# A change to a kernel

A Trainium2 kernel in raw Bass. Each change is traced through the code before it is run; then its result is given, and at the end why.

## The inputs

From the reference program:

~~~python
kernel_name = 'mk_decoder_postln_d1_seqx_r8_d112e0'
~~~

The reference program's inputs, by name, type and shape:

~~~text
x: float32 [4, 256, 128]
ctx_1024: float32 [4, 256, 128]
mask_BxSxS2_if1: int32 [4, 256, 256]
L0_attn_Wq: float32 [128, 128]
L0_attn_Wk: float32 [128, 128]
L0_attn_Wv: float32 [128, 128]
L0_attn_Wo: float32 [128, 128]
L0_attn_b_o: float32 [128]
L0_attn_rel_k_emb: float32 [65, 8]
L0_attn_rel_v_emb: float32 [65, 8]
L0_xattn_Wq: float32 [128, 128]
L0_xattn_bq: float32 [128]
L0_xattn_Wk: float32 [128, 128]
L0_xattn_bk: float32 [128]
L0_xattn_Wv: float32 [128, 128]
L0_xattn_bv: float32 [128]
L0_xattn_Wo: float32 [128, 128]
L0_xattn_bo: float32 [128]
L0_ffn_w1_w: float32 [512, 128]
L0_ffn_w1_s: float32 [512]
L0_ffn_w2_w: float32 [512, 128]
L0_ffn_w2_s: float32 [512]
L0_ffn_h1_w: float32 [512, 512]
L0_ffn_h1_s: float32 [512]
L0_ffn_h2_w: float32 [512, 512]
L0_ffn_h2_s: float32 [512]
L0_ffn_w3_w: float32 [128, 512]
L0_ffn_w3_s: float32 [128]
~~~

## The kernel

This version passes the check below.

~~~python
from contextlib import ExitStack
import concourse.bass as bass
from concourse import mybir
F32 = mybir.dt.float32
BF16 = mybir.dt.bfloat16
I32 = mybir.dt.int32
ALU = mybir.AluOpType
ACT = mybir.ActivationFunctionType
AX = mybir.AxisListType
P = 128
B, S, D = 4, 256, 128
H, DK = 16, 8
G, K4 = 4, 4
PAIRS = H // 2
STACK = [(0, 0), (0, 1), (0, 2), (1, 0), (1, 1), (2, 0)]
SHIFT = len(STACK) * DK
WIDE = 128
TOK = B * S
NT = TOK // P
HID = 512
NO = HID // P
MAX_REL = 32
NREL = 2 * MAX_REL + 1
BLK = 64
WIN = [0, 32, 96, 128]
VWIN = WIN + [(w + P) % S for w in WIN]
EPS = 1e-5
NEG = -1.0e9
HALO = 384
BH = B * H
VC = DK + 1
HI, MID, LO = range(P, P + 3)
def build(nc, x, xT, ctxT, mask, consts, ones, wqT, wkT, wvT, woT, b_o, relk, relv, relv_far,
          xwq, xbq, xwk, xbk, xwv, xbv, xwo, xbo,
          w1, s1, w2, s2, h1, hs, h2, w3, s3, out):
    with ExitStack() as ctx:
        def sb(name, shape, dt=F32, stack=ctx):
            return stack.enter_context(nc.sbuf_tensor(name, shape, dt))
        def sem(name):
            return ctx.enter_context(nc.semaphore(name))
        ps = ctx.enter_context(nc.psum_tensor("ps", [P, 8, 512], F32))
        con = sb("con", [P, P + 8])
        ident = con[:, 0:P]
        x_nat = sb("x_nat", [P, NT, D])
        ctx_sb = sb("ctx_sb", [P, TOK])
        wo_sb = sb("wo_sb", [P, D])
        xw_sb = sb("xw_sb", [P, 4, D])
        rows = sb("rows", [P, 4, D])
        cols = sb("cols", [P, 2 + 4 * NO])
        near = sb("near", [P, S, BH])
        rv = sb("rv", [P, P * DK + WIDE - 2 * DK])
        pvs = sb("pvs", [P, 2, BH, VC])
        half_pow = sb("half_pow", [P, NT])
        mv = sb("mv", [P, 3, NT, 2])
        rstd = sb("rstd", [P, 3, NT])
        stats = sb("stats", [P, NT, 6])
        early = ExitStack()
        xT_sb = sb("xT_sb", [P, B, HALO], stack=early)
        wv_sb = sb("wv_sb", [P, D], stack=early)
        table = sb("table", [P, 2 * P], BF16, stack=early)
        rvfar = sb("rvfar", [P, 4, DK], stack=early)
        q_st = sb("q_st", [P, PAIRS, 2, B, S], BF16, stack=early)
        k_st = sb("k_st", [P, PAIRS, B, 2 * S], BF16, stack=early)
        V_RUN = 2 * B * 2 * H * 2 * VC
        vw = sb("vw", [P, V_RUN + WIDE - 2 * VC], stack=early)
        vw_at = vw[:, 0:V_RUN].rearrange("p (b s f h e d) -> p b s f h e d", b=B, s=2, f=2, h=H, e=2)
        mq = sb("mq", [P, 2, B, H], stack=early)
        mr = sb("mr", [P, 2, B, H], stack=early)
        negm = sb("negm", [P, 2, B, H], stack=early)
        negm_left = sb("negm_left", [P, 2, B, H], stack=early)
        negm_bf = sb("negm_bf", [P, 2, 2, B, H], BF16, stack=early)
        negm_st = sb("negm_st", [P, 2, B, 3 * H], stack=early)
        mt = sb("mt", [3 * H, B, S], BF16, stack=early)
        with ExitStack() as projecting:
            wq_sb = sb("wq_sb", [P, D], stack=projecting)
            wk_sb = sb("wk_sb", [P, D], stack=projecting)
            relraw = sb("relraw", [P, 2 * P], stack=projecting)
            cut_bf = sb("cut_bf", [P, 2, 2 * P], BF16, stack=projecting)
            q_part = sb("q_part", [P, 2, 3, 512], BF16, stack=projecting)
            k_part = sb("k_part", [P, 2, 3, 2, 2, S], BF16, stack=projecting)
        far = sb("far", [P, 2, 512], stack=early)
        early.close()
        mask_sb = sb("mask_sb", [P, NT, S], I32)
        w1_sb = sb("w1_sb", [P, HID])
        w2_sb = sb("w2_sb", [P, HID])
        h1_sb = sb("h1_sb", [P, NO, HID])
        h2_sb = sb("h2_sb", [P, NO, HID])
        w3_sb = sb("w3_sb", [P, NO, D])
        rvo = sb("rvo", [BH, S, DK])
        lsum = sb("lsum", [P, 2, BH])
        num = sb("num", [P, 2, BH, DK])
        catt = sb("catt", [P, 2, BH, DK])
        cattT = sb("cattT", [P, TOK])
        y = sb("y", [P, NT, D])
        xb = sb("xb", [P, NT, D])
        xn = sb("xn", [P, 3, NT, D])
        xnT = sb("xnT", [P, 2, TOK])
        qT = sb("qT", [P, TOK])
        kT = sb("kT", [P, TOK])
        v_nat = sb("v_nat", [P, NT, D])
        keep = sb("keep", [P, NT, S])
        pen = sb("pen", [P, NT, S])
        sc = sb("sc", [P, NT, S])
        smax = sb("smax", [P, NT])
        ssum = sb("ssum", [P, NT])
        srec = sb("srec", [P, NT])
        silu = sb("silu", [P, 2, 512])
        flat = near[:, :, :].rearrange("p i m -> p (i m)")
        full, left = (flat[:, n * 3072:(n + 1) * 3072].rearrange("p (f w t) -> p f w t", f=2, w=3) for n in range(2))
        cut = flat[:, 2 * 3072:2 * 3072 + 5 * 2 * P].rearrange("p (n u) -> p n u", n=5)
        hid = flat[:, 0:3 * NO * TOK].rearrange("p (l o t) -> p l o t", l=3, o=NO)
        rest = 3 * NO * TOK
        pT = flat[:, rest:rest + 2 * TOK].rearrange("p (t j i) -> p t j i", t=NT, j=2)
        cT = flat[:, rest + 2 * TOK:rest + 3 * TOK]
        q_way = nc.dram_tensor("q_way", [len(STACK), D, TOK], BF16, kind="Internal").ap()
        k_way = nc.dram_tensor("k_way", [len(STACK), D, 2 * TOK], BF16, kind="Internal").ap()
        m_way = nc.dram_tensor("m_way", [B, 3, 2, PAIRS, S], BF16, kind="Internal").ap()
        ld_first, ld_mid, ld_late = sem("ld_first"), sem("ld_mid"), sem("ld_late")
        ld_weights = sem("ld_weights")
        proj_ready, full_done, parts_done = sem("proj_ready"), sem("full_done"), sem("parts_done")
        ones_placed, zeros_set = sem("ones_placed"), sem("zeros_set")
        parts_out = [sem(f"parts_out{n}") for n in range(2)]
        stacked = [sem(f"stacked{n}") for n in range(2)]
        dve_step = sem("dve_step")
        ones_set, v_ready = sem("ones_set"), sem("v_ready")
        v_copied = [sem("v_copied_win"), sem("v_copied_far")]
        table_done = sem("table_done")
        rel_ready, rel_copied = sem("rel_ready"), sem("rel_copied")
        nat_ready, nat_read = sem("nat_ready"), sem("nat_read")
        dist_ready, dist_read = sem("dist_ready"), sem("dist_read")
        negm_done, negm_turned, negm_copied = sem("negm_done"), sem("negm_turned"), sem("negm_copied")
        shift_out = [sem(f"shift_out{b}") for b in range(B)]
        shift_placed = [sem(f"shift_placed{b}") for b in range(B)]
        near_ready, far_ready, near_added = sem("near_ready"), sem("far_ready"), sem("near_added")
        exp_near, exp_far = sem("exp_near"), sem("exp_far")
        pv_done, pv_ready, pv_copied = sem("pv_done"), sem("pv_ready"), sem("pv_copied")
        relv_ready, relv_even, relv_odd = sem("relv_ready"), sem("relv_even"), sem("relv_odd")
        relv_turned, catt_done = sem("relv_turned"), sem("catt_done")
        cattT_ready, cattT_copied = sem("cattT_ready"), sem("cattT_copied")
        kT_ready, kT_copied = sem("kT_ready"), sem("kT_copied")
        xv_ready, xv_copied = sem("xv_ready"), sem("xv_copied")
        att_ready, ln_var, ln_rstd = sem("att_ready"), sem("ln_var"), sem("ln_rstd")
        y_done, pool_step = sem("y_done"), sem("pool_step")
        xn_done, xnT_ready, xnT_copied = sem("xn_done"), sem("xnT_ready"), sem("xnT_copied")
        qT_ready, qT_copied = sem("qT_ready"), sem("qT_copied")
        xs_ready, xs_max, xs_exp, xs_norm = sem("xs_ready"), sem("xs_max"), sem("xs_exp"), sem("xs_norm")
        xs_masked = sem("xs_masked")
        pT_ready, pT_copied = sem("pT_ready"), sem("pT_copied")
        cT_ready, cT_copied = sem("cT_ready"), sem("cT_copied")
        gate_ready, silu_done, gate_done = sem("gate_ready"), sem("silu_done"), sem("gate_done")
        mid1_ready, mid1_done = sem("mid1_ready"), sem("mid1_done")
        mid2_ready, mid2_done = sem("mid2_ready"), sem("mid2_done")
        ffn_ready, stored = sem("ffn_ready"), sem("stored")
        N_FIRST, N_MID, N_LATE, N_WEIGHTS = 5, 5, 14, 6
        Q_WAYS = 6
        def heads_of(near, b, half, g):
            return near[:, half * P:(half + 1) * P, :].rearrange("p i (h b) -> p b h i", b=B)[
                :, b, K4 * g:K4 * g + K4, :]
        def units():
            for q in range(B * 2 * G):
                yield q, q // 8, q // G % 2, q % G
        block = ctx.enter_context(nc.Block())
        @block.sync
        def _(sp):
            for dst, src in ((xT_sb, xT), (wq_sb, wqT), (wk_sb, wkT), (con, consts), (relraw, relk)):
                sp.dma_start(dst[:], src).then_inc(ld_first, 16)
            for side in range(2):
                r = side * BLK + SHIFT
                sp.dma_start(k_st[r:(side + 1) * BLK].rearrange("p a b j -> p (a b j)"),
                             ones.partition_broadcast(BLK - SHIFT)).then_inc(ones_placed, 16)
            for dst, src in ((wv_sb[:], wvT), (wo_sb[:], woT),
                             (x_nat[:], x.rearrange("(t p) d -> p t d", p=P)), (rvfar[:], relv_far)):
                sp.dma_start(dst, src).then_inc(ld_mid, 16)
            slide = bass.AP(relv.tensor, 0, [[DK, P], [1, P * DK + WIDE - 2 * DK]])
            sp.dma_start(rv[:], slide).then_inc(ld_mid, 16)
            for half in range(2):
                sp.wait_ge(parts_done, 3 * (half + 1))
                for p, (qp, kp) in enumerate(STACK):
                    sp.dma_start(q_way[p, :, half * 512:(half + 1) * 512],
                                 q_part[:, half, qp, :]).then_inc(parts_out[half], 16)
                    sp.dma_start(k_way[p, :, half * 1024:(half + 1) * 1024],
                                 k_part[:, half, kp].rearrange("p b s j -> p (b s j)")).then_inc(parts_out[half], 16)
                if half == 0:
                    sp.wait_ge(zeros_set, 1)
                sp.wait_ge(parts_out[half], 16 * 2 * Q_WAYS)
                for e in range(2):
                    for p in range(len(STACK)):
                        r = slice(e * BLK + p * DK, e * BLK + (p + 1) * DK)
                        sp.dma_start(q_st[r, :, e, 2 * half:2 * half + 2, :].rearrange("p a b i -> p a (b i)"),
                                     q_way[p].rearrange("(a e d) t -> e d a t", e=2, d=DK)
                                     [e, :, :, half * 512:(half + 1) * 512]).then_inc(stacked[half], 16)
                        sp.dma_start(k_st[r, :, 2 * half:2 * half + 2, :].rearrange("p a b i -> p a (b i)"),
                                     k_way[p].rearrange("(a e d) t -> e d a t", e=2, d=DK)
                                     [e, :, :, half * 1024:(half + 1) * 1024]).then_inc(stacked[half], 16)
            late = ((ctx_sb[:], ctxT), (xw_sb[:, 0, :], xwq), (xw_sb[:, 1, :], xwk), (xw_sb[:, 2, :], xwv),
                    (xw_sb[:, 3, :], xwo),
                    (rows[:, 0, :], b_o.partition_broadcast(P)), (rows[:, 1, :], xbv.partition_broadcast(P)),
                    (rows[:, 2, :], xbo.partition_broadcast(P)), (rows[:, 3, :], s3.partition_broadcast(P)),
                    (cols[:, 0:1], xbq), (cols[:, 1:2], xbk),
                    (cols[:, 2:2 + NO], s1), (cols[:, 2 + NO:2 + 2 * NO], s2),
                    (cols[:, 2 + 2 * NO:2 + 4 * NO], hs))
            for dst, src in late:
                sp.dma_start(dst, src).then_inc(ld_late, 16)
            for b in range(B):
                sp.wait_ge(negm_copied, b + 1)
                sp.dma_start(m_way[b].rearrange("m e a i -> (m e a) i"), mt[:, b, :]).then_inc(shift_out[b], 16)
                sp.wait_ge(shift_out[b], 16)
                for e in range(2):
                    r = e * BLK + SHIFT
                    sp.dma_start(q_st[r:r + 3, :, e, b, :], m_way[b, :, e]).then_inc(shift_placed[b], 16)
            sp.wait_ge(pv_done, 4 * 8)
            for dst, src in ((mask_sb[:], mask.rearrange("(t p) j -> p t j", p=P)), (w1_sb[:], w1), (w2_sb[:], w2),
                             (h1_sb[:], h1.rearrange("(k p) o -> p k o", p=P)),
                             (h2_sb[:], h2.rearrange("(k p) o -> p k o", p=P)),
                             (w3_sb[:], w3.rearrange("(k p) o -> p k o", p=P))):
                sp.dma_start(dst, src).then_inc(ld_weights, 16)
            sp.wait_ge(xn_done, 3 * NT)
            sp.dma_start(out.rearrange("(t p) d -> p t d", p=P), xn[:, 2]).then_inc(stored, 16)
            sp.wait_ge(stored, 16)
        @block.tensor
        def _(pe):
            mm, turn = nc.tensor.matmul, nc.tensor.transpose
            pe.wait_ge(ld_first, 16 * N_FIRST)
            for n in range(4):
                mm(ps[:, n, :], (wq_sb, wk_sb)[n % 2][:], xT_sb[:, n // 2 * 2:n // 2 * 2 + 2, 0:S],
                   start=True, stop=True).then_inc(proj_ready, 1)
            pe.wait_ge(ld_mid, 16 * N_MID)
            for n in range(2 * B):
                b, side = n // 2, n % 2
                if n >= 2:
                    pe.wait_ge(v_copied[side], n // 2)
                for w in range(4):
                    j0 = VWIN[4 * side + w]
                    last = mm(ps[:, 4 + n % 2, w * D:(w + 1) * D], xT_sb[:, b, j0:j0 + P], wv_sb[:],
                              start=True, stop=True)
                last.then_inc(v_ready, 1)
            def relative(n):
                if n >= 2:
                    pe.wait_ge(rel_copied, n - 1)
                for e in range(8):
                    i = 8 * n + e
                    o = i - WIN[i // BLK]
                    last = mm(ps[:, 6 + n % 2, e * BH:(e + 1) * BH], table[:, P - 1 - o:2 * P - 1 - o],
                              q_st[:, :, :, :, i].rearrange("p a e b -> p (a e b)"), start=True, stop=True)
                last.then_inc(rel_ready, 1)
            def natural(b, half, g):
                u = (2 * b + half) * G + g
                for pair in range(2):
                    n = 2 * u + pair
                    if n >= 2:
                        pe.wait_ge(nat_read, n - 1)
                    for e in range(2):
                        last = mm(ps[:, n % 2, e * S:(e + 1) * S],
                                  q_st[:, 2 * g + pair, e, b, half * P:(half + 1) * P],
                                  k_st[:, 2 * g + pair, b, S:2 * S], start=True, stop=True)
                    last.then_inc(nat_ready, 1)
                if u >= 1:
                    pe.wait_ge(dist_read, u)
                if half == 0 and g == 0 and b >= 1:
                    pe.wait_ge(negm_copied, b)
                for k in range(K4):
                    last = mm(ps[:, 2, k * 66:k * 66 + 66],
                              q_st[:, 2 * g + k // 2, k % 2, b, half * P:(half + 1) * P],
                              table[:, P - 1 - MAX_REL:P - 1 - MAX_REL + 66], start=True, stop=True)
                last.then_inc(dist_ready, 1)
            def turn_maxima(b):
                pe.wait_ge(negm_done, b + 1)
                for half in range(2):
                    last = turn(ps[0:3 * H, 2, half * P:(half + 1) * P], negm_st[:, half, b, :], ident)
                last.then_inc(negm_turned, 1)
            def scores(q, b, half, g):
                if q == 0:
                    pe.wait_ge(v_copied[0], B)
                    pe.wait_ge(v_copied[1], B)
                if q % 8 == 0:
                    pe.wait_ge(shift_placed[b], 16 * 2)
                if q >= 2:
                    pe.wait_ge(near_added, q - 1)
                    pe.wait_ge(exp_far, q - 1)
                for what, bank, done in ((0, 3 + q % 2, near_ready), (1, 5 + q % 2, far_ready)):
                    if q < 2 and what == 1:
                        pe.wait_ge(rel_copied, S // 8)
                    for pair in range(2):
                        for e in range(2):
                            blk = 2 * half + e
                            j0 = (S + WIN[blk], WIN[blk] + P)[what]
                            o = ps[:, bank, pair * S:(pair + 1) * S].rearrange(
                                "p (k f i) -> p k f i", k=2, f=2)[:, :, e, :]
                            last = mm(o, k_st[:, 2 * g + pair, b, j0:j0 + P],
                                      q_st[:, 2 * g + pair, :, b, blk * BLK:(blk + 1) * BLK],
                                      start=True, stop=True)
                    last.then_inc(done, 1)
            def vw_run(b, side, half, h):
                at = (((b * 2 + side) * 2 + half) * H + h) * 2 * VC
                return vw[:, at:at + WIDE]
            def values(q, b, half, g):
                pe.wait_ge(exp_near, q + 1)
                pe.wait_ge(exp_far, q + 1)
                if g == 0:
                    if q == 0:
                        pe.wait_ge(rel_copied, S // 8)
                    else:
                        pe.wait_ge(pv_copied, q // G)
                for k in range(K4):
                    h = K4 * g + k
                    o = ps[:, 7, h * 2 * VC:h * 2 * VC + WIDE]
                    mm(o, near[:, half * P:(half + 1) * P, h * B + b], vw_run(b, 0, half, h),
                       start=True, stop=False)
                    last = mm(o, far[:, q % 2, k * P:(k + 1) * P], vw_run(b, 1, half, h),
                              start=False, stop=True)
                last.then_inc(pv_done, 1)
            pe.wait_ge(full_done, 6)
            pe.wait_ge(stacked[0], 16 * 4 * len(STACK))
            pe.wait_ge(ones_placed, 16 * 2)
            pe.wait_ge(table_done, 1)
            for u in range(2 * G):
                natural(0, u // G, u % G)
            turn_maxima(0)
            pe.wait_ge(stacked[1], 16 * 4 * len(STACK))
            for n in range(S // 8):
                relative(n)
            before = None
            for q, b, half, g in units():
                scores(q, b, half, g)
                if b + 1 < B:
                    natural(b + 1, half, g)
                if before:
                    values(*before)
                before = (q, b, half, g)
                if q % 8 == 7 and b + 1 < B:
                    turn_maxima(b + 1)
            values(*before)
            for n in range(S // 2):
                job, o = n // 16, 2 * n - WIN[2 * n // BLK]
                if n % 16 == 0 and job >= 4:
                    pe.wait_ge(relv_even, job - 3)
                    pe.wait_ge(relv_odd, job - 3)
                c0, r0 = n % 16 * 2 * DK, (P - 2 - o) * DK
                last = mm(ps[:, job % 4, c0:c0 + WIDE], near[:, 2 * n:2 * n + 2, :].rearrange("p i m -> p (i m)"),
                          rv[:, r0:r0 + WIDE], start=True, stop=True)
                if n % 16 == 15:
                    last.then_inc(relv_ready, 1)
            pe.wait_ge(ld_late, 16 * N_LATE)
            pe.wait_ge(exp_far, 4 * 8)
            pe.wait_ge(pv_copied, 2 * B)
            for n in range(2):
                mm(ps[:, 6 + n, :], xw_sb[:, 1, :], ctx_sb[:, n * 512:(n + 1) * 512],
                   start=True, stop=True).then_inc(kT_ready, 1)
            pe.wait_ge(near_added, 4 * 8)
            pe.wait_ge(relv_even, 8)
            pe.wait_ge(relv_odd, 8)
            for half in range(2):
                for d in range(DK):
                    last = turn(ps[:, 4 + half, d * BH:(d + 1) * BH], rvo[:, half * P:(half + 1) * P, d],
                                con[0:BH, 0:BH])
                last.then_inc(relv_turned, 1)
            for n in range(2):
                for e in range(4):
                    t = 4 * n + e
                    last = mm(ps[:, 2 + n, e * D:(e + 1) * D], ctx_sb[:, t * P:(t + 1) * P], xw_sb[:, 2, :],
                              start=True, stop=True)
                last.then_inc(xv_ready, 1)
            pe.wait_ge(catt_done, 2)
            for n in range(2):
                for e in range(4):
                    t = 4 * n + e
                    last = turn(ps[:, n, e * P:(e + 1) * P],
                                catt[:, t % 2, t // 2 * H:(t // 2 + 1) * H, :].rearrange("p h d -> p (h d)"), ident)
                last.then_inc(cattT_ready, 1)
            for n in range(2):
                pe.wait_ge(cattT_copied, n + 1)
                for e in range(4):
                    t = 4 * n + e
                    last = mm(ps[:, 4 + n, e * D:(e + 1) * D], cattT[:, t * P:(t + 1) * P], wo_sb[:],
                              start=True, stop=True)
                last.then_inc(att_ready, 1)
            def turn_x(layer):
                if layer == 0:
                    pe.wait_ge(kT_copied, 2)
                for n in range(2):
                    pe.wait_ge(xn_done, NT * layer + 4 * n + 4)
                    for e in range(4):
                        t = 4 * n + e
                        last = turn(ps[:, 6 + n, e * P:(e + 1) * P], xn[:, layer, t, :], ident)
                    last.then_inc(xnT_ready, 1)
            turn_x(0)
            for n in range(2):
                pe.wait_ge(xnT_copied, n + 1)
                mm(ps[:, n, :], xw_sb[:, 0, :], xnT[:, 0, n * 512:(n + 1) * 512],
                   start=True, stop=True).then_inc(qT_ready, 1)
            pe.wait_ge(xv_copied, 2)
            for n in range(4):
                pe.wait_ge(qT_copied, n // 2 + 1)
                for e in range(2):
                    t = 2 * n + e
                    last = mm(ps[:, 2 + n, e * S:(e + 1) * S], qT[:, t * P:(t + 1) * P],
                              kT[:, n * S:(n + 1) * S], start=True, stop=True)
                last.then_inc(xs_ready, 1)
            for n in range(4):
                pe.wait_ge(xs_norm, 2 * n + 2)
                for e in range(4):
                    last = turn(ps[:, (6 + n) % 8, e * P:(e + 1) * P],
                                sc[:, 2 * n + e // 2, e % 2 * P:(e % 2 + 1) * P], ident)
                last.then_inc(pT_ready, 1)
            for b in range(B):
                pe.wait_ge(pT_copied, b + 1)
                for jh in range(2):
                    last = mm(ps[:, 2 + b // 2, b % 2 * S:(b % 2 + 1) * S], v_nat[:, 2 * b + jh, :],
                              pT[:, 2 * b:2 * b + 2, jh, :], start=(jh == 0), stop=(jh == 1))
                if b % 2:
                    last.then_inc(cT_ready, 1)
            for n in range(2):
                pe.wait_ge(cT_copied, n + 1)
                for e in range(4):
                    t = 4 * n + e
                    last = mm(ps[:, 4 + n, e * D:(e + 1) * D], cT[:, t * P:(t + 1) * P], xw_sb[:, 3, :],
                              start=True, stop=True)
                last.then_inc(att_ready, 1)
            turn_x(1)
            pe.wait_ge(ld_weights, 16 * N_WEIGHTS)
            for n in range(2 * NO):
                th, o = n // NO, n % NO
                if o == 0:
                    pe.wait_ge(xnT_copied, 3 + th)
                if n >= 2:
                    pe.wait_ge(gate_done, n - 1)
                bank = n % 2 * 2
                mm(ps[:, bank, :], w1_sb[:, o * P:(o + 1) * P], xnT[:, 1, th * 512:(th + 1) * 512],
                   start=True, stop=True)
                mm(ps[:, bank + 1, :], w2_sb[:, o * P:(o + 1) * P], xnT[:, 1, th * 512:(th + 1) * 512],
                   start=True, stop=True).then_inc(gate_ready, 1)
            for w, bank0, src, ready, given, free in (
                    (h1_sb, 4, 0, mid1_ready, gate_done, mid1_done), (h2_sb, 0, 1, mid2_ready, mid1_done, mid2_done)):
                for n in range(2 * NO):
                    th, o = n // NO, n % NO
                    pe.wait_ge(given, NO * (th + 1))
                    if src == 1 and n == 0:
                        pe.wait_ge(gate_done, 2 * NO)
                    if n >= 4:
                        pe.wait_ge(free, n - 3)
                    for k in range(NO):
                        last = mm(ps[:, bank0 + n % 4, :], w[:, k, o * P:(o + 1) * P],
                                  hid[:, src, k, th * 512:(th + 1) * 512], start=(k == 0), stop=(k == NO - 1))
                    last.then_inc(ready, 1)
            pe.wait_ge(mid1_done, 2 * NO)
            for n in range(2):
                pe.wait_ge(mid2_done, NO * (n + 1))
                for e in range(4):
                    t = 4 * n + e
                    for k in range(NO):
                        last = mm(ps[:, 4 + n, e * D:(e + 1) * D], hid[:, 2, k, t * P:(t + 1) * P],
                                  w3_sb[:, k, :], start=(k == 0), stop=(k == NO - 1))
                last.then_inc(ffn_ready, 1)
        @block.scalar
        def _(act):
            run = nc.scalar.activation
            act.wait_ge(ld_first, 16 * N_FIRST)
            first, final = relraw[:, 0:1], relraw[:, 2 * P - 2:2 * P - 1]
            for half in range(2):
                act.wait_ge(proj_ready, 2 * half + 1)
                run(full[:, half, 0, :], ps[:, 2 * half, :], ACT.Copy).then_inc(full_done, 1)
                act.wait_ge(proj_ready, 2 * half + 2)
                for side, bias in ((0, final), (1, first)):
                    run(full[:, half, 1 + side, :], ps[:, 2 * half + 1, :], ACT.Identity,
                        bias=bias).then_inc(full_done, 1)
            act.wait_ge(ones_set, 1)
            for b in range(B):
                act.wait_ge(v_ready, 2 * b + 1)
                for half in range(2):
                    last = run(vw_at[:, b, 0, half, :, :, 0:DK].rearrange("p h e d -> p e h d"),
                               ps[:, 4, half * S:(half + 1) * S].rearrange("p (e h d) -> p e h d", e=2, h=H), ACT.Copy)
                last.then_inc(v_copied[0], 1)
            for n in range(S // 8):
                act.wait_ge(rel_ready, n + 1)
                run(near[:, 8 * n:8 * n + 8, :].rearrange("p i m -> p (i m)"), ps[:, 6 + n % 2, :],
                    ACT.Copy).then_inc(rel_copied, 1)
            def copy_maxima(b):
                act.wait_ge(negm_turned, b + 1)
                run(mt[:, b, :], ps[0:3 * H, 2, 0:S], ACT.Copy).then_inc(negm_copied, 1)
            copy_maxima(0)
            for q, b, half, g in units():
                act.wait_ge(far_ready, q + 1)
                if q >= 2:
                    act.wait_ge(pv_done, q - 1)
                run(far[:, q % 2, :], ps[:, 5 + q % 2, :], ACT.Exp, scale=float(DK) ** -0.5).then_inc(exp_far, 1)
                act.wait_ge(near_added, q + 1)
                tile = heads_of(near, b, half, g)
                run(tile, tile, ACT.Exp, scale=float(DK) ** -0.5).then_inc(exp_near, 1)
                if q % 8 == 7 and b + 1 < B:
                    copy_maxima(b + 1)
            for n in range(8):
                act.wait_ge(relv_ready, n + 1)
                run(rvo[:, 32 * n + 1:32 * (n + 1):2, :],
                    ps[BH:P, n % 4, 0:32 * DK].rearrange("p (i e d) -> p i e d", e=2, d=DK)[:, :, 0, :],
                    ACT.Copy).then_inc(relv_odd, 1)
            for n in range(2):
                act.wait_ge(kT_ready, n + 1)
                run(kT[:, n * 512:(n + 1) * 512], ps[:, 6 + n, :], ACT.Identity, bias=cols[:, 1:2]).then_inc(kT_copied, 1)
            for n in range(2):
                act.wait_ge(cattT_ready, n + 1)
                run(cattT[:, n * 512:(n + 1) * 512], ps[:, n, :], ACT.Copy).then_inc(cattT_copied, 1)
            for n in range(2):
                act.wait_ge(xnT_ready, n + 1)
                run(xnT[:, 0, n * 512:(n + 1) * 512], ps[:, 6 + n, :], ACT.Copy).then_inc(xnT_copied, 1)
            for n in range(2):
                act.wait_ge(qT_ready, n + 1)
                run(qT[:, n * 512:(n + 1) * 512], ps[:, n, :], ACT.Identity, bias=cols[:, 0:1]).then_inc(qT_copied, 1)
            for t in range(NT):
                act.wait_ge(xs_max, t // 2 + 1)
                run(sc[:, t, :], sc[:, t, :], ACT.Exp, bias=smax[:, t:t + 1],
                    accum_out=ssum[:, t:t + 1]).then_inc(xs_exp, 1)
            for n in range(4):
                act.wait_ge(pT_ready, n + 1)
                run(pT[:, 2 * n:2 * n + 2, :, :].rearrange("p t j i -> p (t j i)"), ps[:, (6 + n) % 8, :],
                    ACT.Copy).then_inc(pT_copied, 1)
            for n in range(2):
                act.wait_ge(cT_ready, n + 1)
                run(cT[:, n * 512:(n + 1) * 512], ps[:, 2 + n, :], ACT.Copy).then_inc(cT_copied, 1)
            for n in range(2):
                act.wait_ge(xnT_ready, 3 + n)
                run(xnT[:, 1, n * 512:(n + 1) * 512], ps[:, 6 + n, :], ACT.Copy).then_inc(xnT_copied, 1)
            for n in range(2 * NO):
                act.wait_ge(gate_ready, n + 1)
                if n >= 2:
                    act.wait_ge(gate_done, n - 1)
                run(silu[:, n % 2, :], ps[:, n % 2 * 2, :], ACT.Silu,
                    scale=cols[:, 2 + n % NO:3 + n % NO]).then_inc(silu_done, 1)
            for bank0, dst, ready, done in ((4, 1, mid1_ready, mid1_done), (0, 2, mid2_ready, mid2_done)):
                for n in range(2 * NO):
                    th, o = n // NO, n % NO
                    act.wait_ge(ready, n + 1)
                    c0 = 2 + (1 + dst) * NO + o
                    run(hid[:, dst, o, th * 512:(th + 1) * 512], ps[:, bank0 + n % 4, :], ACT.Gelu,
                        scale=cols[:, c0:c0 + 1]).then_inc(done, 1)
        @block.gpsimd
        def _(pool):
            nc.gpsimd.memset(vw[:], 1.0).then_inc(ones_set, 1)
            nc.gpsimd.memset(half_pow[:], -0.5).then_inc(pool_step, 1)
            pool.wait_ge(pool_step, 1)
            for layer in range(3):
                for n in range(2):
                    pool.wait_ge(ln_var, 2 * layer + n + 1)
                    r = rstd[:, layer, 4 * n:4 * n + 4]
                    nc.gpsimd.tensor_scalar(r, mv[:, layer, 4 * n:4 * n + 4, 1], EPS, None, ALU.add
                                            ).then_inc(pool_step, 1)
                    pool.wait_ge(pool_step, 2 + 2 * layer + n)
                    nc.gpsimd.tensor_tensor(r, r, half_pow[:, 4 * n:4 * n + 4], ALU.pow).then_inc(ln_rstd, 1)
        @block.vector
        def _(dve):
            v = nc.vector
            steps = [0]
            def settle(ins):
                steps[0] += 1
                ins.then_inc(dve_step, 1)
                dve.wait_ge(dve_step, steps[0])
            def col(c):
                return con[:, c:c + 1]
            v.memset(q_st[:].rearrange("p a e b i -> p (a e b i)").bitcast(F32), 0.0).then_inc(zeros_set, 1)
            def cut_parts(whole, rest, parts):
                settle(v.tensor_copy(parts[0], whole))
                settle(v.tensor_tensor(rest, whole, parts[0], ALU.subtract))
                settle(v.tensor_copy(parts[1], rest))
                return v.tensor_tensor(parts[2], rest, parts[1], ALU.subtract)
            for half in range(2):
                for what in range(3):
                    dve.wait_ge(full_done, 3 * half + what + 1)
                    if what == 0:
                        whole, rest = full[:, half, 0, :], left[:, half, 0, :]
                        parts = [q_part[:, half, m, :] for m in range(3)]
                    else:
                        whole, rest = (t[:, half, what, :].rearrange("p (b j) -> p b j", b=2) for t in (full, left))
                        parts = [k_part[:, half, m, :, what - 1, :] for m in range(3)]
                    cut_parts(whole, rest, parts).then_inc(parts_done, 1)
            dve.wait_ge(ld_first, 16 * N_FIRST)
            settle(v.tensor_scalar(cut[:, 0, :], relraw[:], relraw[:, 0:1], None, ALU.subtract))
            settle(cut_parts(cut[:, 0, :], cut[:, 1, :], [cut_bf[:, 0, :], cut_bf[:, 1, :], cut[:, 2, :]]))
            settle(v.tensor_scalar(cut[:, 3, :], cut_bf[:, 0, :], col(HI), None, ALU.mult))
            settle(v.scalar_tensor_tensor(cut[:, 4, :], cut_bf[:, 1, :], col(MID), cut[:, 3, :], ALU.mult, ALU.add))
            v.scalar_tensor_tensor(table[:], cut[:, 2, :], col(LO), cut[:, 4, :],
                                   ALU.mult, ALU.add).then_inc(table_done, 1)
            dve.wait_ge(ones_set, 1)
            dve.wait_ge(ld_mid, 16 * N_MID)
            for b in range(B):
                dve.wait_ge(v_ready, 2 * b + 2)
                for half in range(2):
                    last = v.tensor_tensor(
                        vw_at[:, b, 1, half, :, :, 0:DK].rearrange("p h e d -> p e h d"),
                        ps[:, 5, half * S:(half + 1) * S].rearrange("p (e h d) -> p e h d", e=2, h=H),
                        rvfar[:, 2 * half:2 * half + 2, :].unsqueeze(2).to_broadcast([P, 2, H, DK]), ALU.add)
                last.then_inc(v_copied[1], 1)
            def maxima(b, half, g):
                u = (2 * b + half) * G + g
                for pair in range(2):
                    n, h = 2 * u + pair, K4 * g + 2 * pair
                    dve.wait_ge(nat_ready, n + 1)
                    v.tensor_reduce(mq[:, half, b, h:h + 2], ps[:, n % 2, :].rearrange("p (h j) -> p h j", h=2),
                                    AX.X, ALU.max).then_inc(nat_read, 1)
                dve.wait_ge(dist_ready, u + 1)
                v.tensor_reduce(mr[:, half, b, K4 * g:K4 * g + K4],
                                ps[:, 2, 0:K4 * 66].rearrange("p (h r) -> p h r", h=K4),
                                AX.X, ALU.max).then_inc(dist_read, 1)
            def shift(b):
                dve.wait_ge(dist_read, 8 * (b + 1))
                settle(v.scalar_tensor_tensor(negm[:, :, b, :], mq[:, :, b, :], -1.0, mr[:, :, b, :],
                                              ALU.mult, ALU.subtract))
                st = [negm_st[:, :, b, m * H:(m + 1) * H].rearrange("p f (e a) -> p f a e", e=2) for m in range(3)]
                def by_pair(t):
                    return t.rearrange("p f (a e) -> p f a e", e=2)
                whole, rest = negm[:, :, b, :], negm_left[:, :, b, :]
                bf = [negm_bf[:, m, :, b, :] for m in range(2)]
                settle(cut_parts(whole, rest, [bf[0], bf[1], negm[:, :, b, :]]))
                v.tensor_copy(st[0], by_pair(bf[0]))
                v.tensor_copy(st[1], by_pair(bf[1]))
                settle(v.tensor_copy(st[2], by_pair(negm[:, :, b, :])))
                dve.nop().then_inc(negm_done, 1)
            def add_relative(q, b, half, g):
                dve.wait_ge(near_ready, q + 1)
                if q == 0:
                    dve.wait_ge(rel_copied, S // 8)
                tile = heads_of(near, b, half, g)
                v.tensor_tensor(tile, ps[:, 3 + q % 2, :].rearrange("p (k i) -> p k i", k=K4), tile,
                                ALU.add).then_inc(near_added, 1)
            def copy_values(q, b, half):
                dve.wait_ge(pv_done, q + 1)
                for e in range(2):
                    r = slice(e * BLK, (e + 1) * BLK)
                    last = v.tensor_copy(pvs[r, half, b * H:(b + 1) * H, :],
                                         ps[r, 7, 0:2 * VC * H].rearrange("p (h e d) -> p h e d", e=2, d=VC)[:, :, e, :])
                last.then_inc(pv_copied, 1)
            for half in range(2):
                for g in range(G):
                    maxima(0, half, g)
            shift(0)
            for q, b, half, g in units():
                if q % G == 0 and q:
                    pass
                add_relative(q, b, half, g)
                if b + 1 < B:
                    maxima(b + 1, half, g)
                if q % G == 1 and q > G:
                    copy_values(q - 2, (q - 2) // 8, (q - 2) // G % 2)
                if q % 8 == 7 and b + 1 < B:
                    shift(b + 1)
            copy_values(4 * 8 - 1, B - 1, 1)
            for n in range(8):
                dve.wait_ge(relv_ready, n + 1)
                v.tensor_copy(rvo[:, 32 * n:32 * (n + 1):2, :],
                              ps[0:BH, n % 4, 0:32 * DK].rearrange("p (i e d) -> p i e d", e=2, d=DK)[:, :, 1, :]
                              ).then_inc(relv_even, 1)
            dve.wait_ge(pv_copied, 2 * B)
            settle(v.reciprocal(lsum[:], pvs[:, :, :, DK]))
            for half in range(2):
                dve.wait_ge(relv_turned, half + 1)
                for b in range(B):
                    turned = ps[:, 4 + half, :].rearrange("p (d h b) -> p b h d", d=DK, b=B)[:, b]
                    last = v.tensor_tensor(num[:, half, b * H:(b + 1) * H, :], turned,
                                           pvs[:, half, b * H:(b + 1) * H, 0:DK], ALU.add)
                settle(last)
                v.tensor_tensor(catt[:, half], num[:, half], lsum[:, half, :].unsqueeze(2).to_broadcast([P, BH, DK]),
                                ALU.mult).then_inc(catt_done, 1)
            dve.wait_ge(ld_late, 16 * N_LATE)
            dve.wait_ge(ld_weights, 16 * N_WEIGHTS)
            v.tensor_scalar(keep[:], mask_sb[:], 0.0, None, ALU.not_equal)
            v.tensor_scalar(pen[:], mask_sb[:], 0.0, NEG, ALU.is_equal, ALU.mult)
            for n in range(2):
                dve.wait_ge(xv_ready, n + 1)
                v.tensor_tensor(v_nat[:, 4 * n:4 * n + 4, :], ps[:, 2 + n, :].rearrange("p (t d) -> p t d", t=4),
                                rows[:, 1:2, :].to_broadcast([P, 4, D]), ALU.add).then_inc(xv_copied, 1)
            def residual(base, bias_row):
                settle(v.tensor_tensor(xb[:], base, rows[:, bias_row:bias_row + 1, :].to_broadcast([P, NT, D]),
                                       ALU.add))
            def norm(layer, ready, count, scale=None):
                for n in range(2):
                    dve.wait_ge(ready, count + n + 1)
                    t0 = slice(4 * n, 4 * n + 4)
                    src = ps[:, 4 + n, :].rearrange("p (t d) -> p t d", t=4)
                    if scale is not None:
                        settle(v.tensor_tensor(y[:, t0, :], src, scale, ALU.mult))
                        src = y[:, t0, :]
                    settle(v.tensor_tensor(y[:, t0, :], src, (xb if layer < 2 else xn[:, 1])[:, t0, :], ALU.add))
                    for t in range(4 * n, 4 * n + 4):
                        last = v.bn_stats(stats[:, t, :], y[:, t, :])
                    settle(last)
                    for t in range(4 * n, 4 * n + 4):
                        last = v.bn_aggr(mv[:, layer, t, :], stats[:, t, :])
                    last.then_inc(ln_var, 1)
                    dve.wait_ge(ln_rstd, 2 * layer + n + 1)
                    for t in range(4 * n, 4 * n + 4):
                        v.tensor_scalar(xn[:, layer, t, :], y[:, t, :], mv[:, layer, t, 0:1],
                                        rstd[:, layer, t:t + 1], ALU.subtract, ALU.mult).then_inc(xn_done, 1)
            residual(x_nat[:], 0)
            norm(0, att_ready, 0)
            dve.wait_ge(xn_done, NT)
            residual(xn[:, 0], 2)
            for n in range(4):
                dve.wait_ge(xs_ready, n + 1)
                two = slice(2 * n, 2 * n + 2)
                settle(v.scalar_tensor_tensor(sc[:, two, :], ps[:, 2 + n, :].rearrange("p (t j) -> p t j", t=2),
                                              float(D) ** -0.5, keep[:, two, :], ALU.mult, ALU.mult))
                settle(v.tensor_tensor(sc[:, two, :], sc[:, two, :], pen[:, two, :], ALU.add))
                v.tensor_reduce(smax[:, two], sc[:, two, :], AX.X, ALU.max, negate=True).then_inc(xs_max, 1)
            for t in range(NT):
                dve.wait_ge(xs_exp, t + 1)
                settle(v.reciprocal(srec[:, t:t + 1], ssum[:, t:t + 1]))
                v.tensor_scalar(sc[:, t, :], sc[:, t, :], srec[:, t:t + 1], None, ALU.mult).then_inc(xs_norm, 1)
            norm(1, att_ready, 2)
            for n in range(2 * NO):
                th, o = n // NO, n % NO
                dve.wait_ge(silu_done, n + 1)
                v.scalar_tensor_tensor(hid[:, 0, o, th * 512:(th + 1) * 512], ps[:, n % 2 * 2 + 1, :],
                                       cols[:, 2 + NO + o:3 + NO + o], silu[:, n % 2, :],
                                       ALU.mult, ALU.mult).then_inc(gate_done, 1)
            norm(2, ffn_ready, 0, rows[:, 3:4, :].to_broadcast([P, 4, D]))
def kernel(**inputs):
    import ml_dtypes
    import numpy as np
    import concourse.bacc as bacc
    from concourse.bass_utils import run_bass_kernel_spmd
    a = {k.replace("L0_", ""): np.asarray(v) for k, v in inputs.items()}
    tokens = a["x"].reshape(TOK, D)
    around = [j % S for j in range(HALO)]
    clipped = [min(max(u - (P - 1), -MAX_REL), MAX_REL) + MAX_REL for u in range(2 * P + WIDE // DK)]
    far_rows = [[(0 if (w + P) + c >= S else NREL - 1) for w in WIN] for c in range(P)]
    consts = np.zeros((P, P + 8), np.float32)
    consts[:, :P] = np.eye(P, dtype=np.float32)
    for r in range(P):
        if r % BLK < SHIFT:
            consts[r, HI + STACK[r % BLK // DK][1]] = 1
    def columns(s):
        return s.reshape(-1, P).T
    arrays = dict(
        x=tokens, xT=a["x"].transpose(2, 0, 1)[:, :, around],
        ctxT=a["ctx_1024"].reshape(TOK, D).T, mask=a["mask_BxSxS2_if1"].reshape(TOK, S),
        consts=consts, ones=np.ones(PAIRS * B * 2 * S, ml_dtypes.bfloat16),
        wqT=a["attn_Wq"].T, wkT=a["attn_Wk"].T, wvT=a["attn_Wv"].T, woT=a["attn_Wo"].T, b_o=a["attn_b_o"],
        relk=np.tile(a["attn_rel_k_emb"][clipped[:2 * P]].T, (H, 1)),
        relv=a["attn_rel_v_emb"][clipped], relv_far=a["attn_rel_v_emb"][far_rows],
        xwq=a["xattn_Wq"].T, xbq=a["xattn_bq"].reshape(D, 1), xwk=a["xattn_Wk"].T, xbk=a["xattn_bk"].reshape(D, 1),
        xwv=a["xattn_Wv"].T, xbv=a["xattn_bv"], xwo=a["xattn_Wo"].T, xbo=a["xattn_bo"],
        w1=a["ffn_w1_w"].T, s1=columns(a["ffn_w1_s"]), w2=a["ffn_w2_w"].T, s2=columns(a["ffn_w2_s"]),
        h1=a["ffn_h1_w"].T, hs=np.concatenate([columns(a["ffn_h1_s"]), columns(a["ffn_h2_s"])], 1),
        h2=a["ffn_h2_w"].T, w3=a["ffn_w3_w"].T, s3=a["ffn_w3_s"])
    arrays = {k: np.ascontiguousarray(v) for k, v in arrays.items()}
    nc = bacc.Bacc("TRN2", target_bir_lowering=False, num_devices=1)
    ap = {k: nc.dram_tensor("in_" + k, v.shape, mybir.dt.from_np(v.dtype), kind="ExternalInput").ap()
          for k, v in arrays.items()}
    result = nc.dram_tensor("out", (TOK, D), F32, kind="ExternalOutput").ap()
    build(nc, *(ap.get(n) for n in (
        "x", "xT", "ctxT", "mask", "consts", "ones", "wqT", "wkT", "wvT", "woT", "b_o", "relk", "relv", "relv_far",
        "xwq", "xbq", "xwk", "xbk", "xwv", "xbv", "xwo", "xbo",
        "w1", "s1", "w2", "s2", "h1", "hs", "h2", "w3", "s3")), result)
    r = run_bass_kernel_spmd(nc, [{"in_" + k: v for k, v in arrays.items()}], core_ids=[0])
    return r.results[0]["out"].reshape(B, S, D)
~~~

## The check

Each version is built for the chip and then run in the instruction-level simulator with its race detector on. The run must end, and the outputs must be finite and agree with the reference within bounds. A version can fail by a data race, a semaphore race, a deadlock, NaN or inf, wrong values, a read of memory that it has not written, or a refusal by the build. The simulator fills memory that was never written with NaN and refuses most reads of bytes that still belong to an earlier tile.

## Change 1, to the kernel above

~~~diff
--- before.py
+++ after.py
@@ -316,19 +316,24 @@
             for u in range(2 * G):
                 natural(0, u // G, u % G)
             turn_maxima(0)
+            for u in range(2):
+                natural(1, 0, u)
             pe.wait_ge(stacked[1], 16 * 4 * len(STACK))
             for n in range(S // 8):
                 relative(n)
+                if n % 4 == 3 and n // 4 < 6:
+                    u = 2 + n // 4
+                    natural(1, u // G, u % G)
             before = None
             for q, b, half, g in units():
                 scores(q, b, half, g)
-                if b + 1 < B:
-                    natural(b + 1, half, g)
+                if q % 8 == 0 and b + 1 < B:
+                    turn_maxima(b + 1)
+                if b + 2 < B:
+                    natural(b + 2, half, g)
                 if before:
                     values(*before)
                 before = (q, b, half, g)
-                if q % 8 == 7 and b + 1 < B:
-                    turn_maxima(b + 1)
             values(*before)
             for n in range(S // 2):
                 job, o = n // 16, 2 * n - WIN[2 * n // BLK]
@@ -470,24 +475,24 @@
                     last = run(vw_at[:, b, 0, half, :, :, 0:DK].rearrange("p h e d -> p e h d"),
                                ps[:, 4, half * S:(half + 1) * S].rearrange("p (e h d) -> p e h d", e=2, h=H), ACT.Copy)
                 last.then_inc(v_copied[0], 1)
+            def copy_maxima(b):
+                act.wait_ge(negm_turned, b + 1)
+                run(mt[:, b, :], ps[0:3 * H, 2, 0:S], ACT.Copy).then_inc(negm_copied, 1)
+            copy_maxima(0)
             for n in range(S // 8):
                 act.wait_ge(rel_ready, n + 1)
                 run(near[:, 8 * n:8 * n + 8, :].rearrange("p i m -> p (i m)"), ps[:, 6 + n % 2, :],
                     ACT.Copy).then_inc(rel_copied, 1)
-            def copy_maxima(b):
-                act.wait_ge(negm_turned, b + 1)
-                run(mt[:, b, :], ps[0:3 * H, 2, 0:S], ACT.Copy).then_inc(negm_copied, 1)
-            copy_maxima(0)
             for q, b, half, g in units():
                 act.wait_ge(far_ready, q + 1)
                 if q >= 2:
                     act.wait_ge(pv_done, q - 1)
                 run(far[:, q % 2, :], ps[:, 5 + q % 2, :], ACT.Exp, scale=float(DK) ** -0.5).then_inc(exp_far, 1)
+                if q % 8 == 0 and b + 1 < B:
+                    copy_maxima(b + 1)
                 act.wait_ge(near_added, q + 1)
                 tile = heads_of(near, b, half, g)
                 run(tile, tile, ACT.Exp, scale=float(DK) ** -0.5).then_inc(exp_near, 1)
-                if q % 8 == 7 and b + 1 < B:
-                    copy_maxima(b + 1)
             for n in range(8):
                 act.wait_ge(relv_ready, n + 1)
                 run(rvo[:, 32 * n + 1:32 * (n + 1):2, :],
@@ -627,20 +632,19 @@
                     last = v.tensor_copy(pvs[r, half, b * H:(b + 1) * H, :],
                                          ps[r, 7, 0:2 * VC * H].rearrange("p (h e d) -> p h e d", e=2, d=VC)[:, :, e, :])
                 last.then_inc(pv_copied, 1)
-            for half in range(2):
-                for g in range(G):
-                    maxima(0, half, g)
-            shift(0)
+            for b in range(2):
+                for half in range(2):
+                    for g in range(G):
+                        maxima(b, half, g)
+                shift(b)
             for q, b, half, g in units():
-                if q % G == 0 and q:
-                    pass
                 add_relative(q, b, half, g)
-                if b + 1 < B:
-                    maxima(b + 1, half, g)
+                if b + 2 < B:
+                    maxima(b + 2, half, g)
                 if q % G == 1 and q > G:
                     copy_values(q - 2, (q - 2) // 8, (q - 2) // G % 2)
-                if q % 8 == 7 and b + 1 < B:
-                    shift(b + 1)
+                if q % 8 == 7 and b + 2 < B:
+                    shift(b + 2)
             copy_values(4 * 8 - 1, B - 1, 1)
             for n in range(8):
                 dve.wait_ge(relv_ready, n + 1)
~~~

### Trace

1. The diff in order.
 - PE prologue: `natural(1, 0, 0)` and `natural(1, 0, 1)` are added before `stacked[1]`. Six more calls go inside the `relative` loop (banks 0, 1, 2; `nat_ready`, `dist_ready`).
 - PE unit loop: `turn_maxima(b + 1)` moves from q % 8 == 7 to q % 8 == 0, and `natural` runs two batches ahead.
 - ACT: `copy_maxima(0)` moves from after the 32 `rel_copied` copies to before them. Later copies move to q % 8 == 0, after the far exp (bank 2, `mt`, `negm_copied`).
 - DVE: `maxima` and `shift` for batches 0 and 1 run up front, then `maxima(b + 2)` and `shift(b + 2)`. A dead `pass` goes.

2. Are the operands of `natural(1, ...)` present before `stacked[1]`? The half-0 DMAs write `q_st[r, :, e, 2 * half:2 * half + 2, :]`, which is batches 0 and 1, and the same batches of `k_st`. PE has already waited for `stacked[0]` at 16 * 4 * 6 = 384, which is 24 DMAs. The ones rows come with `ones_placed` 32, and the zero rows with `zeros_set`, which SP waits for before stacking. Batch 1 is complete, so this closes.

3. Do the order and counts of `natural` agree with DVE? PE issues u = 0..7, then 8, 9, then 10..15 at n = 3, 7, 11, 15, 19, 23. DVE takes u = 0..7, `shift(0)`, u = 8..15, `shift(1)`.
 - At u = 8 the indices are n = 16 and 17. PE waits `nat_read` 15 and 16, then `dist_read` 8, then `negm_copied` 1.
 - At u = 15, n = 31 waits `nat_read` 30.
 - In the unit loop q = 0 issues u = 16, q = 15 issues u = 31, and DVE makes the same sixteen `maxima` calls after `add_relative`.
 The counts match.

4. Is bank 2 safe when a transpose and the distance product alternate? `turn_maxima(0)` waits `negm_done` 1, and that follows `dist_read` 8 in `shift(0)`. `natural(1, 0, 0)` writes bank 2 only after `negm_copied` 1.
 - `turn_maxima(1)` at q = 0 waits `negm_done` 2, after `dist_read` 16. `natural(2, 0, 0)` then waits `negm_copied` 2.
 - At q = 8, `negm_done` 3 follows `dist_read` 24, then `negm_copied` 3 is awaited. At q = 16, `negm_done` 4 covers `dist_read` 32, and no `natural` follows.
 No two engines meet in bank 2.

5. Can the queues block one another? ACT at `copy_maxima(0)` needs `negm_turned` 1, for which PE needs only `shift(0)`. DVE reaches that through its `v_ready` loop and `maxima(0)`, and none of it waits on `rel_copied`. PE then waits `negm_copied` 1 inside `natural(1, 0, 0)`, which ACT supplies.
 - During the relative loop, `relative(3)` waits `rel_copied` 2. ACT is free to give it, and DVE drains the `natural` products.
 - At q = 0, PE does `scores(0)` then `turn_maxima(1)`. ACT does the far exp, then `copy_maxima(1)`. DVE has finished `shift(1)` already.
 - At q = 8, `scores(8)` waits `near_added` 7, `exp_far` 7 and `shift_placed[1]` 32, fed by `negm_copied` 2 from q = 0. `shift(2)` sits at DVE's q = 7, after `near_added` 8. At q = 24, `shift_placed[3]` comes from the copy at q = 16.
 No cycle appears.

6. What did the old position of `copy_maxima(0)` hold back? SP waits `negm_copied` 1 for b = 0, writes `m_way[0]`, waits `shift_out[0]` 16, then runs `sp.dma_start(q_st[r:r + 3, :, e, b, :], m_way[b, :, e])`. With SHIFT = 6 * 8 = 48 this writes partitions 48..50 for e = 0 and 112..114 for e = 1, batch 0, all eight pairs, all 256 positions i. Before the change ACT raised `negm_copied` to 1 only after all its copies, the last waiting `rel_ready` 32. That made every `relative` product finished before SP could write.

7. Does `relative` touch those bytes? Its moving operand is `q_st[:, :, :, :, i].rearrange("p a e b -> p (a e b)")`: all 128 partitions, all pairs, both e, all four batches. At n = 0 it reads i = 0..7, at n = 16 i = 128..135, at n = 31 i = 248..255. Batch 0, partitions 48..50, e = 0 lies in each read. The overlap is exact.

8. Does another wait order the two after the change? The possible orderings were taken in turn.
 - DMA before read: `relative` waits `stacked[1]` and later `rel_copied`. The first `shift_placed[0]` wait is in `scores(0)`, after all 32 `relative` calls.
 - Read before DMA: SP waits `parts_done`, `zeros_set`, `parts_out`, `negm_copied` and `shift_out`. None depends on a `relative` product. `negm_copied` 1 now comes before ACT's first `rel_ready` wait.
 - SP issues 14 late DMAs first without waiting for them, so they give no order.
 PE on its side holds `relative(0)` only for `stacked[1]`, then needs 256 products paced by ACT copies. The accesses are unordered and may well overlap in time. The Trainium skill's overview says the engines are independent and unsynchronised concurrent access to memory is a hazard.

9. Would the values hide it? `table` rows 48..50 and 112..114 are multiplied by HI, MID and LO columns, which `consts` leaves at 0 where r % 64 >= 48. Old zeros or new finite shifts both contribute 0, so the output stays the same. The race in the memory accesses remains for a detector.

10. Does batch 1 have the same exposure? `negm_copied` 2 follows `copy_maxima(1)`, placed after the 32 copies and the far exp of q = 0, so all `relative` products are complete. `natural(1, ...)` reads batch 1 only, disjoint from the batch 0 write, and `natural(0, ...)` finished before `negm_done` 1. Only batch 0's placement is open.

11. Weighing: bank 2, the counts, the queue order and the early operands all close. The open fault is the batch 0 shift DMA into `q_st` against the `relative` reads, unordered on every schedule and numerically harmless. The forecast is a data race report.

Verdict before the run: it fails with a data race (chance of passing: 5 in 100).

### Result

The version failed with a data race.

~~~text
RaceCondition: Single-core race (core 0)
WRITE(q_st) without proper synchronization with prior op READ(q_st) which is PE instruction #119, but this WRITE is only synchronized with PE instructions through #102. The current op is SDMA packets on HWDGE queue of SP (qSPDynamicHW) engines 0,1,2 (#99 on engine 0).
Prior Instruction I-347 :  PE Matmult wait:S[stacked1]>=384 out=[dt.float32@ps_set+3072:[[4096, 128], [1, 64]]] in=[dt.bfloat16@q_st_set:[[16384, 128], [256, 64]], dt.bfloat16@table_set+127:[[256, 128], [1, 128]]] start_tensor_calc=True stop_tensor_calc=True tile_size=(128, 128) tile_position=(0, 0) 
Current Instruction I-158 :  SP DMACopy wait:S[shift_out0]>=16 out=[dt.bfloat16@q_st_set+786432:[[16384, 3], [2048, 8], [1, 256]]] in=[dt.bfloat16@m_way_set:[[4096, 3], [256, 8], [1, 256]]] queue=qSPDynamicHW mode=Copy oob_is_err=True cce_op=AluOpType.bypass single_packet=False ant_dge_precooked=True  update:S[shift_placed0]+=16
~~~

## Trying a fix

Steps 6 to 8 found it. I-158 is SP's shift DMA into `q_st`: offset 786432 = 48 * 16384, batch 0, e = 0, after `shift_out0` 16. PE instruction #119, I-347, reads batch 0 in `relative(0)`, i = 0; SP is ordered only through #102. Waiting for `rel_ready` 32 supplies the lost order.

~~~diff
--- before.py
+++ after.py
@@ -206,4 +206,6 @@
                 sp.dma_start(m_way[b].rearrange("m e a i -> (m e a) i"), mt[:, b, :]).then_inc(shift_out[b], 16)
                 sp.wait_ge(shift_out[b], 16)
+                if b == 0:
+                    sp.wait_ge(rel_ready, S // 8)
                 for e in range(2):
                     r = e * BLK + SHIFT
~~~

The last increment of `rel_ready` follows all 256 `relative` matmuls, so both batch 0 placements come after every such read. The count 32 is final, so no later increment can race with it. `relative` needs only ACT copies and DVE's reads of `natural` products, neither waiting on `shift_placed`, so no cycle appears. Batch 1 and later are placed after the copies anyway. The main risk is a second hidden race in the reordered loops; the counts recheck cleanly. Chance of passing: 91 in 100.

The patched version passed the check.

The run confirms that `rel_ready` 32 closes the race and that the count and queues hold; the patched version was not run on a chip. This cures the fault with no surplus order, since all 32 groups read the written rows. It gives up batch 0's early placement, not its `m_way` write. The forecast's "`relative` needs only ACT copies and DVE's reads" is false: it also waits for `stacked[1]`, fed by SP's earlier DMAs.

## Why change 1 failed

The rule, from the message, is that a DMA's write needs synchronisation with a compute engine's prior read of the same bytes. Before the change, `negm_copied` 1 followed the ACT copy that waits for `rel_ready` 32, and this protected the same SP lines.

By the code, `table` is zero in rows 48..50 and 112..114, and old zeros or finite shifts give the same product. A chip's result would likely be unharmed (not run), so only the checker is known to object.

The trace in hindsight. The trace's forecast was right. Steps 6 to 8 decided it: the lost `rel_ready` 32 ordering, the exact byte overlap, and the search for another wait.

One side remark is false and another is unsupported. Step 8 says that PE holds `relative(0)` only for `stacked[1]`, but `natural(1, 0, 0)` stands earlier in PE's queue and waits for `dist_read` 8 and `negm_copied` 1, as steps 3 and 5 state. That wait puts `relative(0)` after the copy and not after SP's DMA, so the accesses remain unordered. Step 5 says "DVE has finished `shift(1)` already" at q = 0, but nothing before that point proves it. The order comes from `pe.wait_ge(negm_done, b + 1)` with value 2, and the step's conclusion of no cycle stands, because `shift(1)` needs nothing from the unit loop.

The pass of the patched version, which leaves the `natural(1, ...)` calls where the change put them, also supports the bank 2, count and queue-order findings.

To carry over. When a copy that signals a DMA is moved earlier on its queue, list the reads and writes that its old place proved complete. Check whether the DMA's destination overlaps them, even in rows that are multiplied by zero, and whether another wait still orders them.
